# A change to a kernel

A Trainium2 kernel in raw Bass. Each change is traced through the code before it is run; then its result is given, and at the end why.

## The inputs

From the reference program:

~~~python
kernel_name = 'mk_seq_preln_d1_jaxref_r8_d16aee'
_drawn_inputs = setup_inputs
def setup_inputs(seed: int=0):
    np.random.seed(seed)
    _w = jnp.asarray
    def _L0_attn_setup():
        import jax, jax.numpy as jnp
        import numpy as np
        LN_EPS = 1e-05
        def _phi(x):
            return jax.nn.elu(x) + 1.0
        key = jax.random.key(seed)
        ks = jax.random.split(key, 5)
        B, N, D = (4, 1024, 128)
        s = 1.0 / np.sqrt(D)
        return {'H': jax.random.normal(ks[0], (B, N, D), dtype=jnp.float32), 'W_qkv': jax.random.normal(ks[1], (3 * D, D), dtype=jnp.float32) * s, 'b_qkv': jax.random.normal(ks[2], (3 * D,), dtype=jnp.float32) * 0.01, 'W_proj': jax.random.normal(ks[3], (D, D), dtype=jnp.float32) * s, 'b_proj': jax.random.normal(ks[4], (D,), dtype=jnp.float32) * 0.01, 'gamma': jnp.ones((D,), dtype=jnp.float32), 'beta': jnp.zeros((D,), dtype=jnp.float32)}
    _L0_attn_in = _L0_attn_setup()
    def _L0_ffn_setup():
        import jax, jax.numpy as jnp
        import numpy as np
        D_MODEL = 128
        HIDDEN = 512
        N_EXPERTS = 8
        TOP_K = 2
        key = jax.random.key(seed)
        k_x, k_r, k_w1, k_w2 = jax.random.split(key, 4)
        x = jax.random.normal(k_x, (2, 128, D_MODEL), dtype=jnp.float32)
        Wr = jax.random.normal(k_r, (D_MODEL, N_EXPERTS), dtype=jnp.float32) * 0.02
        W1 = jax.random.normal(k_w1, (N_EXPERTS, D_MODEL, HIDDEN), dtype=jnp.float32) * 0.02
        W2 = jax.random.normal(k_w2, (N_EXPERTS, HIDDEN, D_MODEL), dtype=jnp.float32) * 0.02
        return {'x': x, 'Wr': Wr, 'W1': W1, 'W2': W2}
    _L0_ffn_in = _L0_ffn_setup()
    _d = {'L0_attn_H': _L0_attn_in['H'], 'L0_attn_W_qkv': _L0_attn_in['W_qkv'], 'L0_attn_b_qkv': _L0_attn_in['b_qkv'], 'L0_attn_W_proj': _L0_attn_in['W_proj'], 'L0_attn_b_proj': _L0_attn_in['b_proj'], 'L0_attn_gamma': _L0_attn_in['gamma'], 'L0_attn_beta': _L0_attn_in['beta'], 'L0_ffn_Wr': _L0_ffn_in['Wr'], 'L0_ffn_W1': _L0_ffn_in['W1'], 'L0_ffn_W2': _L0_ffn_in['W2']}
    _x0 = _d['L0_attn_H']
    _d['L0_attn_H'] = jax.random.normal(jax.random.fold_in(jax.random.key(seed), 1), (16, 256, 128), dtype=_x0.dtype)
    del _x0
    return _d
def setup_inputs(seed=0):
    import zlib
    import numpy as np
    out = dict(_drawn_inputs(seed))
    spreads = {'L0_attn_gamma': (1.0, 0.2), 'L0_attn_beta': (0.0, 0.1)}
    factors = {'L0_ffn_Wr': 4.756, 'L0_ffn_W1': 4.547, 'L0_ffn_W2': 4.492}
    for name, (base, spread) in spreads.items():
        noise = np.random.default_rng([zlib.crc32(name.encode()), seed]).standard_normal(out[name].shape)
        drawn = base * np.exp(spread * noise) if base else spread * noise
        out[name] = jnp.asarray(drawn.astype(out[name].dtype))
    for name, factor in factors.items():
        out[name] = (out[name] * factor).astype(out[name].dtype)
    return out
~~~

## The kernel

This version passes the check below. Parts that the changes do not touch are left out, as marked.

~~~python
from contextlib import ExitStack
import concourse.bass as bass
from concourse import mybir
ALU = mybir.AluOpType
ACT = mybir.ActivationFunctionType
AX = mybir.AxisListType
F32 = mybir.dt.float32
F16 = mybir.dt.float16
BF16 = mybir.dt.bfloat16
I32 = mybir.dt.int32
P = 128
LN_EPS = 1e-5
DEN_MIN = 1e-6
NEG_HUGE = -3.0e38
class Item:
    def __init__(self, unroll, j, c, j_min=0):
        self.unroll, self.j, self.c = unroll, j, c
        self.n = unroll * j + c
        self.least = unroll * (j if isinstance(j, int) else j_min) + c
    def slot(self, k):
        return self.c % k
    def round(self):
        return self.j + self.c // self.unroll
    def least_round(self):
        return self.least // self.unroll
def build(nc, x, wqkv_t, b_all, wproj_t, gamma, beta, w_router, w1, w2, out):
    D = wproj_t.shape[0]
    TOK = x.shape[0] * x.shape[1] * x.shape[2] // D
    E = w_router.shape[1]
    HID = w1.shape[1] // E
    HEADS = 16
    HD = D // HEADS
    CH = HID // P
    TB = 2
    SEQ = TB * P
    NB = TOK // SEQ
    VW = D + HEADS
    UB = 4
    PT = 2 * TB
    REGION = TOK + P
    ROW = D + 4
    MEAN, RSTD, GATE, TOKEN = D, D + 1, D + 2, D + 3
    NT = TOK // P + E - 1
    UT = 6
    LAG_B, LAG_T = 8, 5
    assert D == P and NB % UB == 0 and HID % P == 0
    R = SEQ // HEADS
    assert R == HEADS == 16
    rows_dram = nc.dram_tensor("expert_rows", [E * REGION, ROW], F32, kind="Internal").ap()
    with ExitStack() as ctx:
        def sb(name, shape, dt=F32):
            return ctx.enter_context(nc.sbuf_tensor(name, shape, dt))
        def ps(name, shape):
            return ctx.enter_context(nc.psum_tensor(name, shape, F32))
        def sem(name):
            return ctx.enter_context(nc.semaphore(name))
# ... lines 57 to 66 left out
        bias_f = sb("bias_f", [P, 5 * D])
        bias_mean = sb("bias_mean", [P, 1])
        bias_r = sb("bias_r", [P, 5 * D])
        bias_s = sb("bias_s", [P, 5 * D])
        bias3 = sb("bias3", [P, 5 * D], BF16)
        bias_h = sb("bias_h", [P, 5 * D], BF16)
# ... lines 73 to 75 left out
        before = sb("before", [P, P], F16)
# ... lines 77 to 79 left out
        neg_half = sb("neg_half", [P, 3, TB])
        first_key = sb("first_key", [P, PT, E])
        token_no = sb("token_no", [P, NB * TB], I32)
# ... lines 83 to 87 left out
        pad_rows = sb("pad_rows", [P, ROW])
        x_sb = sb("x_sb", [P, NB, SEQ])
        stat1 = sb("stat1", [P, 2, TB, 6])
        moments = sb("moments", [P, 2, 3, TB, 2])
# ... lines 92 to 103 left out
        den = sb("den", [P, 2, TB, HEADS])
        rden = sb("rden", [P, 2, TB, HEADS])
# ... lines 106 to 110 left out
        rows = sb("rows", [P, UB, TB, ROW])
        stat3 = sb("stat3", [P, 2, TB, 6])
        logits = sb("logits", [P, PT, E])
        top1 = sb("top1", [P, PT])
# ... lines 115 to 117 left out
        chosen = sb("chosen", [P, PT, E], F16)
        rest = sb("rest", [P, PT, E])
        top2 = sb("top2", [P, PT])
        diff = sb("diff", [P, PT])
        gap = sb("gap", [P, PT])
        exp_gap = sb("exp_gap", [P, PT])
        gate_den = sb("gate_den", [P, PT])
        n_chosen = sb("n_chosen", [P, E])
        seen = sb("seen", [P, E], F16)
        pos_sel = sb("pos_sel", [P, PT, E])
        pos = sb("pos", [P, 2, PT], I32)
# ... lines 129 to 156 left out
        num_ps = bank[5][:, 0:TB * VW].rearrange("p (t c) -> p t c", t=TB)
# ... lines 158 to 165 left out
        S = {n: sem(n) for n in (
# ... lines 167 to 181 left out
        x_in = [sem(f"x_in{c}") for c in range(4)]
        rows_free = [sem(f"rows_free{h}") for h in range(UB)]
        got_in = [sem(f"got_in{h}") for h in range(UT)]
        out_done = [sem(f"out_done{h}") for h in range(UT)]
        X_CHUNKS = [(0, 1), (1, 2), (2, 4), (4, NB)]
        def pass_1(eng, step):
            def peeled(s):
                def at(lag):
                    return Item(UB, (s - lag) // UB, (s - lag) % UB) if 0 <= s - lag < NB else None
                step(s, at)
            first = 2 * UB
            for s in range(first):
                peeled(s)
            with eng.Fori(first // UB, NB // UB) as j:
                for u in range(UB):
                    step(u, lambda lag: Item(UB, j, u - lag, first // UB))
            for s in range(NB, NB + LAG_B):
                peeled(s)
        def pass_2(eng, step):
            def peeled(s):
                def at(lag):
                    return Item(UT, (s - lag) // UT, (s - lag) % UT) if 0 <= s - lag < NT else None
                step(at)
# ... lines 205 to 212 left out
        def pair(b):
            return UB // 2 * b.j + b.c // 2
        def span(b1, b5, b6):
            there = [k for k, b in enumerate((b1, b5, b6)) if b is not None]
            return (there[0], there[-1] + 1) if there else (0, 0)
        def u_count(b1, b5, b6):
            return next(b.n + lag for b, lag in ((b1, 1), (b5, 5), (b6, 6)) if b is not None)
        def x_tile(b, t):
            return x_sb[:, bass.ds(b.n, 1), t * D:t * D + D].rearrange("p a d -> p (a d)")
# ... lines 222 to 224 left out
            def load_x(c):
                lo, hi = X_CHUNKS[c]
                sp.dma_start(x_sb[:, lo:hi, :], x[:, lo:hi, :]).then_inc(x_in[c], 16)
# ... lines 228 to 239 left out
            def step(at):
                t = at(0)
                if t is not None:
                    row = sp.value_load(tile_row[0:1, bass.ds(t.n, 1)], min_val=0, max_val=E * REGION - P)
                    if t.least >= UT:
                        sp.wait_ge(S["done_ready"], t.n - UT + 1)
                    sp.dma_start(got[:, t.slot(UT), :], rows_dram[bass.ds(row, P), :])\
                      .then_inc(got_in[t.slot(UT)], 16)
# ... lines 248 to 251 left out
        def _(pool):
# ... lines 253 to 270 left out
            for m, pat in parts:
                g.affine_select(out=m, in_=m, compare_op=ALU.is_ge, fill=0.0, base=HD - 1,
                                pattern=[[-a, n] for a, n in pat], channel_multiplier=-1)\
                 .then_inc(S["pool_const"], 1)
            def more_constants():
                g.memset(before[:, :], 1.0).then_inc(S["mask_step"], 1)
                g.memset(upto[:, :, :], 1.0).then_inc(S["mask_step"], 1)
                pool.wait_ge(S["mask_step"], 7)
                g.affine_select(out=before[:, :], in_=before[:, :], compare_op=ALU.is_gt, fill=0.0, base=0,
                                pattern=[[1, P]], channel_multiplier=-1)
                g.affine_select(out=upto[:, :, :], in_=upto[:, :, :], compare_op=ALU.is_ge, fill=0.0,
                                base=0, pattern=[[1, E], [-1, E]], channel_multiplier=0)
                g.iota(first_key[:, :, :], pattern=[[0, PT], [-1, E]], base=E, channel_multiplier=0,
                       allow_small_or_imprecise_dtypes=True)
                g.iota(seen[:, :], pattern=[[REGION // P, E]], base=1, channel_multiplier=0,
                       allow_small_or_imprecise_dtypes=True)
                g.iota(token_no[:, :].rearrange("p (b t) -> p b t", t=TB), pattern=[[SEQ, NB], [1, TB]],
                       base=0, channel_multiplier=TB)
                g.iota(region_base[:, :], pattern=[[REGION, E]], base=P, channel_multiplier=0,
                       allow_small_or_imprecise_dtypes=True)
                g.iota(step_128[:, :, :], pattern=[[0, E], [P, TOK // P]], base=0, channel_multiplier=0,
                       allow_small_or_imprecise_dtypes=True)
                g.iota(tile_no[:, :], pattern=[[1, NT]], base=0, channel_multiplier=0,
                       allow_small_or_imprecise_dtypes=True)
                g.iota(tile_end[:, :], pattern=[[P, NT]], base=P, channel_multiplier=0,
                       allow_small_or_imprecise_dtypes=True).then_inc(S["pool_const"], 1)
            def write_padding():
                each = E // UB
                for h in range(UB):
                    g.dma_start(rows_dram.rearrange("(e r) c -> r e c", e=E)[0:P, each * h:each * (h + 1)],
                                pad_rows[:, :].unsqueeze(1).to_broadcast([P, each, ROW]))\
                     .then_inc(rows_free[h], 16)
            def scatter(b, last, tile):
                g.indirect_dma_start(
                    out=rows_dram, in_=rows[:, (b.c - (not last)) % UB, tile, :],
                    out_offset=bass.IndirectOffsetOnAxis(
                        ap=pos[:, (b.c // 2) % 2, TB * last + tile:TB * last + tile + 1], axis=0),
                    in_offset=None, bounds_check=E * REGION - 1, oob_is_err=False)\
                 .then_inc(rows_free[(b.c - (not last)) % UB], 16)
            def step(u, at):
                b1, b2, b5, b6, b7, b8 = at(1), at(2), at(5), at(6), at(7), at(8)
                going = next(((b, last) for b, last in ((b7, 0), (b8, 1))
                              if b is not None and b.c % 2 == 1), None)
                if going:
                    if not going[1]:
                        pool.wait_ge(S["pos_done"], pair(b7) + 1)
                        pool.wait_ge(S["row_tail_done"], b7.n + 1)
                        pool.sem_inc(S["passed_gate"], 1)
                    scatter(*going, 0)
                    scatter(*going, 1)
                lo, hi = span(b1, b5, b6)
                if lo < hi:
                    pool.wait_ge(S["eps_added"], u_count(b1, b5, b6))
                    w = moments[:, u % 2, lo:hi, :, 1]
                    g.tensor_tensor(w, w, neg_half[:, lo:hi, :], ALU.pow).then_inc(S["rstd_done"], 1)
                if b1 is not None and b1.least == 0:
                    write_padding()
                    more_constants()
                if b2 is not None:
                    h = b2.slot(2)
                    if b2.least == 0:
                        pool.wait_ge(S["affine_in"], 32)
                    pool.wait_ge(S["xx_done"], b2.n + 1)
                    g.tensor_tensor(resid[:, b2.slot(UB), :, :], xx[:, h, :, :],
                                    beta_b[:, :].unsqueeze(1).to_broadcast([P, TB, D]), ALU.add)\
                     .then_inc(S["resid_done"], 1)
                if b6 is not None:
                    g.tensor_copy(rows[:, b6.slot(UB), :, TOKEN].bitcast(I32),
                                  token_no[:, bass.ds(TB * b6.n, TB)])
                    pool.wait_ge(S["rstd_done"], u_count(b1, b5, b6))
                    pool.sem_inc(S["passed_gate"], 1)
                    g.tensor_copy(rows[:, b6.slot(UB), :, MEAN:MEAN + 2], moments[:, u % 2, 2, :, :])\
                     .then_inc(S["row_tail_done"], 1)
            pass_1(pool, step)
            def step(at):
                t = at(5)
                if t is not None:
                    pool.wait_ge(S["done_ready"], t.n + 1)
                    pool.sem_inc(S["passed_gate"], 1)
                    g.indirect_dma_start(
                        out=out, out_offset=bass.IndirectOffsetOnAxis(
                            ap=done_token[:, t.slot(UT):t.slot(UT) + 1], axis=0),
                        in_=done[:, t.slot(UT), :], in_offset=None, bounds_check=TOK - 1, oob_is_err=False).then_inc(out_done[t.slot(UT)], 16)
            pass_2(pool, step)
        @block.tensor
        def _(pe):
            t_ = nc.tensor
            pe.wait_ge(S["pool_const"], 2)
            def step(u, at):
                b1, b2, b3, b4, b5, b6 = at(1), at(2), at(3), at(4), at(5), at(6)
                closes = b6 is not None and b6.c % 2 == 1
                n = pair(b6) if closes else None
                if b3 is not None:
                    h = b3.slot(2)
                    pe.wait_ge(S["phik_done"], b3.n + 1)
                    pe.wait_ge(S["v_done"], b3.n + 1)
                    if closes:
# ... lines 368 to 463 left out
            def step(at):
                t3, t4, t5 = at(3), at(4), at(5)
                if t3 is not None:
                    h = t3.slot(2)
                    pe.wait_ge(S["got_n_done"], t3.n + 1)
                    t_.transpose(got_ps[h], got_n[:, h, :], ident[:, :]).then_inc(S["got_in_ps"], 1)
                if t4 is not None:
                    h = t4.slot(2)
                    pe.wait_ge(S["got_T_done"], t4.n + 1)
                    pe.wait_ge(S["w1_tile_done"], t4.n + 1)
                    for c in range(CH):
                        mm = t_.matmul(hid_ps[h][:, c, :], w1_tile[:, h, P * c:P * c + P], got_T[:, h, :],
                                       start=True, stop=True)
                    mm.then_inc(S["hid_in_ps"], 1)
                if t5 is not None:
                    h = t5.slot(2)
                    expert = pe.value_load(tile_expert[0:1, bass.ds(t5.n, 1)], min_val=0, max_val=E - 1)
                    pe.wait_ge(S["hid_done"], t5.n + 1)
                    if t5.least >= 2:
                        pe.wait_ge(S["done_ready"], t5.n - 1)
                    for c in range(CH):
                        mm = t_.matmul(y_ps[h], hid[:, h, c, :], w2_sb[:, bass.ds(expert * HID + P * c, P)],
                                       start=c == 0, stop=c == CH - 1)
                    mm.then_inc(S["y_in_ps"], 1)
# ... lines 488 to 494 left out
            def step(u, at):
                b1, b2, b4, b5, b6 = at(1), at(2), at(4), at(5), at(6)
                if b2 is not None:
                    h = b2.slot(2)
                    for t in range(TB):
                        i = a.activation(xx[:, h, t, :], x_tile(b2, t), ACT.Identity,
                                         bias=nb1[:, h, t:t + 1], scale=rp1[:, h, t:t + 1])
                    i.then_inc(S["xx_done"], 1)
                if b2 is not None:
                    h = b2.slot(2)
                    act.wait_ge(S["kv_in_ps"], b2.n + 1)
                    a.copy(v_sb[:, h, :, 0:D], kv_ps[:, :, D:2 * D]).then_inc(S["v_done"], 1)
                if b4 is not None:
                    act.wait_ge(S["attnT_in_ps"], b4.n + 1)
                    a.copy(attnT[:, b4.slot(2), :], attnT_ps).then_inc(S["attnT_done"], 1)
                if b2 is not None:
                    h = b2.slot(2)
                    a.activation(exp_k[:, h, :, :], kv_ps[:, :, 0:D], ACT.Exp, bias=-1.0).then_inc(S["expk_done"], 1)
                    act.wait_ge(S["q_in_ps"], b2.n + 1)
                    a.activation(exp_q[:, h, :], q_ps, ACT.Exp, bias=-1.0).then_inc(S["expq_done"], 1)
                if b5 is not None:
                    act.wait_ge(S["x1T_in_ps"], b5.n + 1)
                    a.copy(x1T[:, b5.slot(2), :], x1T_ps).then_inc(S["x1T_done"], 1)
                if b1 is not None:
                    h = b1.slot(2)
                    act.wait_ge(S["nb1_done"], b1.n + 1)
                    for t in range(TB):
                        i = a.activation(xn[:, h, t, :], x_tile(b1, t), ACT.Identity,
                                         bias=nb1[:, h, t:t + 1], scale=moments[:, u % 2, 0, t, 1:2])
                    i.then_inc(S["xn_done"], 1)
                if b6 is not None and b6.c % 2 == 1:
                    act.wait_ge(S["gap_done"], pair(b6) + 1)
                    a.activation(exp_gap[:, :], gap[:, :], ACT.Exp).then_inc(S["exp_gap_done"], 1)
                if b4 is not None:
                    h = b4.slot(2)
                    act.wait_ge(S["proj_in_ps"], b4.n + 1)
                    for t in range(TB):
                        i = a.activation(squares[:, h, t, :], proj_ps[h][:, t, 0, :], ACT.Square, scale=D ** -0.5,
                                         accum_out=moments[:, (u + 1) % 2, 1, t, 1:2])
                    i.then_inc(S["moments2_done"], 1)
                if b1 is not None:
                    act.wait_ge(S["xnT_in_ps"], b1.n + 1)
                    a.copy(xnT[:, b1.slot(2), :], xnT_ps).then_inc(S["xnT_done"], 1)
            pass_1(act, step)
            def step(at):
                t3, t5 = at(3), at(5)
                if t5 is not None:
                    h = t5.slot(2)
                    act.wait_ge(S["hid_in_ps"], t5.n + 1)
                    a.activation(hid[:, h, :, :], hid_ps[h], ACT.Gelu).then_inc(S["hid_done"], 1)
                if t3 is not None:
                    h = t3.slot(2)
                    act.wait_ge(S["got_in_ps"], t3.n + 1)
                    a.copy(got_T[:, h, :], got_ps[h]).then_inc(S["got_T_done"], 1)
            pass_2(act, step)
        @block.vector
        def _(dve):
            v = nc.vector
            v.memset(bias3[:, :], 0.0).then_inc(S["bias_step"], 1)
            v.memset(ones_b[:, :], 1.0)
            v.memset(ones_h[:, :], 1.0)
            v.memset(v_sb[:, :, :, D:VW], 1.0)
            ROWS = slice(0, 65)
            def split_bias(lo, hi, name, at_step, ready, by):
                v.tensor_copy(bias3[0:1, lo:hi], bias_f[0:1, lo:hi])
                v.tensor_copy(bias_h[ROWS, lo:hi], bias_f[ROWS, lo:hi]).then_inc(S[name], 1)
                dve.wait_ge(S[name], at_step + 1)
                v.tensor_tensor(bias_r[ROWS, lo:hi], bias_f[ROWS, lo:hi], bias_h[ROWS, lo:hi], ALU.subtract)\
                 .then_inc(S[name], 1)
                dve.wait_ge(S[name], at_step + 2)
                v.tensor_copy(bias_m[64:65, lo:hi], bias_r[64:65, lo:hi]).then_inc(S[name], 1)
                v.tensor_copy(bias3[32:33, lo:hi], bias_r[32:33, lo:hi])
                dve.wait_ge(S[name], at_step + 3)
                v.tensor_tensor(bias_s[64:65, lo:hi], bias_r[64:65, lo:hi], bias_m[64:65, lo:hi], ALU.subtract)\
                 .then_inc(S[name], 1)
                dve.wait_ge(S[name], at_step + 4)
                v.tensor_copy(bias3[64:65, lo:hi], bias_s[64:65, lo:hi]).then_inc(S[ready], by)
            def prepare_biases():
                dve.wait_ge(S["bias_in"], 16)
                dve.wait_ge(S["bias_step"], 1)
                v.tensor_scalar_add(bias_f[ROWS, 0:2 * D], bias_f[ROWS, 0:2 * D], 1.0).then_inc(S["bias_step"], 1)
                dve.wait_ge(S["bias_step"], 2)
                split_bias(0, 3 * D, "bias_step", 2, "dve_const", 2)
            def prepare_projection():
                dve.wait_ge(S["affine_in"], 32)
                dve.wait_ge(S["weights_in"], 48)
                v.tensor_reduce(wproj_mean[:, :], wproj[:, :], AX.X, ALU.add)
                v.tensor_reduce(bias_mean[ROWS, :], bias_f[ROWS, 3 * D:4 * D], AX.X, ALU.add).then_inc(S["proj_step"], 1)
                dve.wait_ge(S["router_mean_in_ps"], 1)
                v.tensor_tensor(wr_c[:, :], wr[:, :], wr_mean_ps, ALU.subtract).then_inc(S["router_const"], 1)
                dve.wait_ge(S["proj_step"], 1)
                v.tensor_scalar_mul(wproj_mean[:, :], wproj_mean[:, :], 1.0 / D)
                v.tensor_scalar_mul(bias_mean[ROWS, :], bias_mean[ROWS, :], 1.0 / D).then_inc(S["proj_step"], 1)
                dve.wait_ge(S["proj_step"], 2)
                v.scalar_tensor_tensor(bias_f[ROWS, 4 * D:5 * D], bias_f[ROWS, 3 * D:4 * D],
                                       bias_mean[ROWS, 0:1], gamma_b[ROWS, :], ALU.subtract, ALU.mult)
                v.tensor_scalar(bias_f[ROWS, 3 * D:4 * D], bias_f[ROWS, 3 * D:4 * D],
                                bias_mean[ROWS, 0:1], None, ALU.subtract).then_inc(S["proj_step"], 1)
                v.tensor_scalar(wproj2[:, 0, :], wproj[:, :], wproj_mean[:, 0:1], None, ALU.subtract)
                v.scalar_tensor_tensor(wproj2[:, 1, :], wproj[:, :], wproj_mean[:, 0:1], gamma_b[:, :],
                                       ALU.subtract, ALU.mult).then_inc(S["proj_const"], 1)
                dve.wait_ge(S["proj_step"], 3)
                split_bias(3 * D, 5 * D, "proj_step", 3, "proj_const", 1)
            def stats(tag, b, out_stat, src):
                for t in range(TB):
                    i = v.bn_stats(out_stat[:, b.slot(2), t, :], src(t))
                i.then_inc(S[f"stats{tag}_done"], 1)
            def aggregate(tag, b, out_mv, stat):
                dve.wait_ge(S[f"stats{tag}_done"], b.n + 1)
                dve.sem_inc(S["passed_gate"], 1)
                for t in range(TB):
                    i = v.bn_aggr(out_mv(t), stat[:, b.slot(2), t, :])
                i.then_inc(S[f"moments{tag}_done"], 1)
            def per_expert(a):
                return a[:, :].unsqueeze(2).to_broadcast([P, PT, E])
            def step(u, at):
# ... lines 611 to 614 left out
                if closes:
                    dve.wait_ge(S["logits_in_ps"], b6.n + 1)
                    v.tensor_copy(logits[:, :, :], logit_ps).then_inc(S["logits_read"], 1)
                if closes:
                    dve.wait_ge(S["logits_read"], n + 1)
                    v.tensor_reduce(top1[:, :], logits[:, :, :], AX.X, ALU.max).then_inc(S["top1_done"], 1)
                lo, hi = span(b1, b5, b6)
                if lo < hi:
# ... lines 623 to 627 left out
                        dve.wait_ge(S["moments3_done"], b6.n + 1)
                    w = moments[:, u % 2, lo:hi, :, 1]
                    v.tensor_scalar_add(w, w, LN_EPS).then_inc(S["eps_added"], 1)
                if b4 is not None:
                    h = b4.slot(2)
                    dve.wait_ge(S["rden_done"], b4.n + 1)
                    v.tensor_tensor(attn[:, h, :, :].rearrange("p d (t g) -> p t g d", t=TB),
                                    num_ps[:, :, 0:D].rearrange("p t (g d) -> p t g d", g=HEADS),
                                    rden[:, h, :, :].unsqueeze(3).to_broadcast([P, TB, HEADS, HD]),
                                    ALU.mult).then_inc(S["attn_done"], 1)
                if b0 is not None:
                    if isinstance(b0.n, int):
                        for c, (first, _) in enumerate(X_CHUNKS):
                            if b0.n == first:
                                dve.wait_ge(x_in[c], 16)
                    stats(1, b0, stat1, lambda t: x_tile(b0, t))
                if closes:
                    dve.wait_ge(S["top1_done"], n + 1)
                    v.tensor_tensor(is_top[:, :, :], logits[:, :, :], per_expert(top1), ALU.is_equal)\
# ... lines 647 to 652 left out
                if closes:
                    if b6.least == 1:
                        dve.wait_ge(S["pool_const"], 5)
                    dve.wait_ge(S["is_top_done"], n + 1)
                    v.tensor_tensor(key[:, :, :], is_top[:, :, :], first_key[:, :, :], ALU.mult)\
                     .then_inc(S["key_done"], 1)
                if b3 is not None:
                    h = b3.slot(2)
                    if b3.least == 0:
                        dve.wait_ge(S["pool_const"], 4)
                    dve.wait_ge(S["sum_in_ps"], b3.n + 1)
                    v.tensor_tensor(kv_sb[:, h, :], sum_ps, head_mask[:, :], ALU.mult)\
                     .then_inc(S["kvsum_done"], 1)
                if closes:
                    dve.wait_ge(S["key_done"], n + 1)
                    v.tensor_reduce(top_key[:, :], key[:, :, :], AX.X, ALU.max).then_inc(S["top_key_done"], 1)
                if closes:
                    dve.wait_ge(S["top_key_done"], n + 1)
                    v.tensor_tensor(chosen[:, :, :], key[:, :, :], per_expert(top_key), ALU.is_equal)\
                     .then_inc(S["chosen_done"], 1)
                if b0 is not None:
                    aggregate(1, b0, lambda t: moments[:, (u + 1) % 2, 0, t, :], stat1)
                if b5 is not None:
                    dve.wait_ge(S["rstd_done"], u_count(b1, b5, b6))
                    dve.wait_ge(S["resid_done"], b5.n + 1)
                    dve.wait_ge(rows_free[b5.slot(UB)], 16 * (1 + TB * b5.round()))
                    for t in range(TB):
                        i = v.scalar_tensor_tensor(rows[:, b5.slot(UB), t, 0:D], proj_ps[b5.slot(2)][:, t, 1, :],
                                                   moments[:, u % 2, 1, t, 1:2], resid[:, b5.slot(UB), t, :],
                                                   ALU.mult, ALU.add)
                    i.then_inc(S["x1_done"], 1)
                if closes:
                    dve.wait_ge(S["chosen_done"], n + 1)
                    v.scalar_tensor_tensor(rest[:, :, :], chosen[:, :, :], NEG_HUGE, logits[:, :, :],
                                           ALU.mult, ALU.add).then_inc(S["rest_done"], 1)
                if closes:
                    v.tensor_reduce(n_chosen[:, :], chosen[:, :, :].rearrange("p t e -> p e t"), AX.X, ALU.add)\
                     .then_inc(S["n_chosen_done"], 1)
                if b1 is not None:
                    h = b1.slot(2)
                    dve.wait_ge(S["rstd_done"], u_count(b1, b5, b6))
                    v.scalar_tensor_tensor(nb1[:, h, :], moments[:, u % 2, 0, :, 0], -1.0,
                                           moments[:, u % 2, 0, :, 1], ALU.mult, ALU.mult)
                    v.tensor_scalar_add(rp1[:, h, :], moments[:, u % 2, 0, :, 1], 1.0).then_inc(S["nb1_done"], 1)
                if closes:
                    dve.wait_ge(S["rest_done"], n + 1)
                    v.tensor_reduce(top2[:, :], rest[:, :, :], AX.X, ALU.max).then_inc(S["top2_done"], 1)
                if closes:
                    dve.wait_ge(S["top2_done"], n + 1)
                    v.tensor_tensor(diff[:, :], top2[:, :], top1[:, :], ALU.subtract).then_inc(S["diff_done"], 1)
                if b2 is not None:
                    h = b2.slot(2)
                    dve.wait_ge(S["expk_done"], b2.n + 1)
                    v.scalar_tensor_tensor(phi_k[:, h, :, :], exp_k[:, h, :, :], 1.0, kv_ps[:, :, 0:D],
                                           ALU.min, ALU.max).then_inc(S["phik_done"], 1)
                if closes:
                    dve.wait_ge(S["row_tail_done"], b6.n + 1)
                    dve.wait_ge(S["diff_done"], n + 1)
                    v.tensor_tensor(gap[:, :].rearrange("p (b t) -> p b t", b=2),
                                    diff[:, :].rearrange("p (b t) -> p b t", b=2),
                                    rows[:, 2 * half:2 * half + 2, :, RSTD], ALU.mult).then_inc(S["gap_done"], 1)
                if b3 is not None:
                    h = b3.slot(2)
                    dve.wait_ge(S["num_in_ps"], b3.n + 1)
                    v.tensor_scalar_max(den[:, h, :, :], num_ps[:, :, D:VW], DEN_MIN).then_inc(S["den_done"], 1)
                if closes:
                    dve.wait_ge(S["ranks_in_ps"], n + 1)
                    v.tensor_tensor(pos_sel[:, :, :], rank_ps, chosen[:, :, :], ALU.mult)\
                     .then_inc(S["pos_sel_done"], 1)
                if closes:
                    dve.wait_ge(S["n_chosen_done"], n + 1)
                    v.tensor_tensor(seen[:, :], seen[:, :], n_chosen[:, :], ALU.add).then_inc(S["seen_done"], 1)
                if b2 is not None:
                    h = b2.slot(2)
                    dve.wait_ge(S["expq_done"], b2.n + 1)
                    v.scalar_tensor_tensor(phi_q[:, h, :].rearrange("p (c r) -> p r c", r=R),
                                           exp_q[:, h, :].rearrange("p (r c) -> p r c", r=R), 1.0,
                                           q_ps.rearrange("p (r c) -> p r c", r=R), ALU.min, ALU.max)\
                     .then_inc(S["phiq_done"], 1)
                if closes:
                    dve.wait_ge(S["pos_sel_done"], n + 1)
                    with nc.allow_low_precision("row numbers are whole and below 2^24"):
                        v.tensor_reduce(pos[:, half, :], pos_sel[:, :, :], AX.X, ALU.add)
                if b5 is not None:
                    dve.wait_ge(S["x1_done"], b5.n + 1)
                    stats(3, b5, stat3, lambda t: rows[:, b5.slot(UB), t, 0:D])
                if closes:
                    dve.wait_ge(S["exp_gap_done"], n + 1)
                    v.tensor_scalar_add(gate_den[:, :], exp_gap[:, :], 1.0).then_inc(S["gate_den_done"], 1)
                if b3 is not None:
                    h = b3.slot(2)
                    dve.wait_ge(S["den_done"], b3.n + 1)
                    v.reciprocal(rden[:, h, :, :], den[:, h, :, :]).then_inc(S["rden_done"], 1)
                if b5 is not None:
                    aggregate(3, b5, lambda t: moments[:, (u + 1) % 2, 2, t, :], stat3)
                if closes:
                    dve.wait_ge(S["gate_den_done"], n + 1)
                    v.reciprocal(rows[:, 2 * half:2 * half + 2, :, GATE],
                                 gate_den[:, :].rearrange("p (b t) -> p b t", b=2)).then_inc(S["pos_done"], 1)
                if b0 is not None and b0.least == 0:
                    prepare_biases()
                if b1 is not None and b1.least == 0:
                    prepare_projection()
            pass_1(dve, step)
            count = [0]
            def link(ins):
                count[0] += 1
                ins.then_inc(S["table_step"], 1)
                dve.wait_ge(S["table_step"], count[0])
# ... lines 762 to 784 left out
            def step(at):
                t2, t3, t5 = at(2), at(3), at(5)
                if t3 is not None:
                    h = t3.slot(2)
                    expert = dve.value_load(tile_expert[0:1, bass.ds(t3.n, 1)], min_val=0, max_val=E - 1)
                    if t3.least >= 2:
                        dve.wait_ge(S["hid_in_ps"], t3.n - 1)
                    v.tensor_copy(w1_tile[:, h, :], w1_sb[:, bass.ds(expert * HID, HID)])\
                     .then_inc(S["w1_tile_done"], 1)
                if t2 is not None:
                    h = t2.slot(2)
                    s = t2.slot(UT)
                    dve.wait_ge(got_in[s], 16 * (t2.round() + 1))
                    if t2.least >= 2:
                        dve.wait_ge(S["got_in_ps"], t2.n - 1)
                    v.tensor_scalar(got_n[:, h, :], got[:, s, 0:D], got[:, s, MEAN:MEAN + 1],
                                    got[:, s, RSTD:RSTD + 1], ALU.subtract, ALU.mult).then_inc(S["got_n_done"], 1)
                if t5 is not None:
                    h = t5.slot(2)
                    s = t5.slot(UT)
                    dve.wait_ge(S["y_in_ps"], t5.n + 1)
                    if t5.least >= UT:
                        dve.wait_ge(out_done[s], 16 * t5.round())
                    v.tensor_copy(done_token[:, s:s + 1], got[:, s, TOKEN:TOKEN + 1].bitcast(I32))
                    v.scalar_tensor_tensor(done[:, s, :], y_ps[h], got[:, s, GATE:GATE + 1], got[:, s, 0:D],
                                           ALU.mult, ALU.add).then_inc(S["done_ready"], 1)
            pass_2(dve, step)
def kernel(L0_attn_H, L0_attn_W_qkv, L0_attn_b_qkv, L0_attn_W_proj, L0_attn_b_proj, L0_attn_gamma,
# ... lines 813 to 816 left out
    H = np.asarray(L0_attn_H)
    B, N, D = H.shape
    W1, W2 = np.asarray(L0_ffn_W1), np.asarray(L0_ffn_W2)
    E, _, HID = W1.shape
# ... lines 821 to 837 left out
    args = [nc.dram_tensor(k, a.shape, F32, kind="ExternalInput").ap() for k, a in arrays.items()]
    args.append(nc.dram_tensor("out", [B * N, D], F32, kind="ExternalOutput").ap())
# ... lines 840 to 843 left out
~~~

## The check

Each version is built for the chip and then run in the instruction-level simulator with its race detector on. The run must end, and the outputs must be finite and agree with the reference within bounds. A version can fail by a data race, a semaphore race, a deadlock, NaN or inf, wrong values, a read of memory that it has not written, or a refusal by the build. The simulator fills memory that was never written with NaN and refuses most reads of bytes that still belong to an earlier tile. The race detector takes semaphore waits and drains, with what follows from them, as order. Queue order serves between TensorE's matmuls and transposes, except in the row-tile case below; on another engine it does not order a compute instruction's write after an earlier compute instruction's read, whatever the distance. It also counts as data races, when nothing orders them, two engines on one PSUM bank and 32-partition quadrant, reads included; two matmuls from different row tiles of one tiling mode into one bank and quadrant; and two Pool instructions in which different Q7 cores both read or both write the same 16 partitions, the cores being counted from each operand's start partition. A wait on an engine's compute instruction covers its earlier compute instructions. Most reads of SBUF or PSUM bytes last written under another tensor's name are refused, padding included.

## Change 1, to the kernel above

~~~diff
--- before.py
+++ after.py
@@ -294,12 +294,11 @@
                        allow_small_or_imprecise_dtypes=True)
                 g.iota(tile_end[:, :], pattern=[[P, NT]], base=P, channel_multiplier=0,
                        allow_small_or_imprecise_dtypes=True).then_inc(S["pool_const"], 1)
-            def write_padding():
+            def write_padding(h):
                 each = E // UB
-                for h in range(UB):
-                    g.dma_start(rows_dram.rearrange("(e r) c -> r e c", e=E)[0:P, each * h:each * (h + 1)],
-                                pad_rows[:, :].unsqueeze(1).to_broadcast([P, each, ROW]))\
-                     .then_inc(rows_free[h], 16)
+                g.dma_start(rows_dram.rearrange("(e r) c -> r e c", e=E)[0:P, each * h:each * (h + 1)],
+                            pad_rows[:, :].unsqueeze(1).to_broadcast([P, each, ROW]))\
+                 .then_inc(rows_free[h], 16)
             def scatter(b, last, tile):
                 g.indirect_dma_start(
                     out=rows_dram, in_=rows[:, (b.c - (not last)) % UB, tile, :],
@@ -309,6 +308,24 @@
                  .then_inc(rows_free[(b.c - (not last)) % UB], 16)
             def step(u, at):
                 b1, b2, b5, b6, b7, b8 = at(1), at(2), at(5), at(6), at(7), at(8)
+                lo, hi = span(b1, b5, b6)
+                if lo < hi:
+                    pool.wait_ge(S["eps_added"], u_count(b1, b5, b6))
+                    w = moments[:, u % 2, lo:hi, :, 1]
+                    g.tensor_tensor(w, w, neg_half[:, lo:hi, :], ALU.pow).then_inc(S["rstd_done"], 1)
+                if b1 is not None and b1.least < UB:
+                    write_padding(b1.least)
+                if b1 is not None and b1.least == UB:
+                    more_constants()
+                if b6 is not None:
+                    if b6.least == 0:
+                        pool.wait_ge(S["pool_const"], 5)
+                    g.tensor_copy(rows[:, b6.slot(UB), :, TOKEN].bitcast(I32),
+                                  token_no[:, bass.ds(TB * b6.n, TB)])
+                    pool.wait_ge(S["rstd_done"], u_count(b1, b5, b6))
+                    pool.sem_inc(S["passed_gate"], 1)
+                    g.tensor_copy(rows[:, b6.slot(UB), :, MEAN:MEAN + 2], moments[:, u % 2, 2, :, :])\
+                     .then_inc(S["row_tail_done"], 1)
                 going = next(((b, last) for b, last in ((b7, 0), (b8, 1))
                               if b is not None and b.c % 2 == 1), None)
                 if going:
@@ -318,14 +335,6 @@
                         pool.sem_inc(S["passed_gate"], 1)
                     scatter(*going, 0)
                     scatter(*going, 1)
-                lo, hi = span(b1, b5, b6)
-                if lo < hi:
-                    pool.wait_ge(S["eps_added"], u_count(b1, b5, b6))
-                    w = moments[:, u % 2, lo:hi, :, 1]
-                    g.tensor_tensor(w, w, neg_half[:, lo:hi, :], ALU.pow).then_inc(S["rstd_done"], 1)
-                if b1 is not None and b1.least == 0:
-                    write_padding()
-                    more_constants()
                 if b2 is not None:
                     h = b2.slot(2)
                     if b2.least == 0:
@@ -334,13 +343,6 @@
                     g.tensor_tensor(resid[:, b2.slot(UB), :, :], xx[:, h, :, :],
                                     beta_b[:, :].unsqueeze(1).to_broadcast([P, TB, D]), ALU.add)\
                      .then_inc(S["resid_done"], 1)
-                if b6 is not None:
-                    g.tensor_copy(rows[:, b6.slot(UB), :, TOKEN].bitcast(I32),
-                                  token_no[:, bass.ds(TB * b6.n, TB)])
-                    pool.wait_ge(S["rstd_done"], u_count(b1, b5, b6))
-                    pool.sem_inc(S["passed_gate"], 1)
-                    g.tensor_copy(rows[:, b6.slot(UB), :, MEAN:MEAN + 2], moments[:, u % 2, 2, :, :])\
-                     .then_inc(S["row_tail_done"], 1)
             pass_1(pool, step)
             def step(at):
                 t = at(5)
@@ -555,18 +557,19 @@
             v.memset(ones_h[:, :], 1.0)
             v.memset(v_sb[:, :, :, D:VW], 1.0)
             ROWS = slice(0, 65)
-            def split_bias(lo, hi, name, at_step, ready, by):
-                v.tensor_copy(bias3[0:1, lo:hi], bias_f[0:1, lo:hi])
+            def split_high(lo, hi, name, at_step):
                 v.tensor_copy(bias_h[ROWS, lo:hi], bias_f[ROWS, lo:hi]).then_inc(S[name], 1)
                 dve.wait_ge(S[name], at_step + 1)
                 v.tensor_tensor(bias_r[ROWS, lo:hi], bias_f[ROWS, lo:hi], bias_h[ROWS, lo:hi], ALU.subtract)\
                  .then_inc(S[name], 1)
+            def split_low(lo, hi, name, at_step, ready, by):
                 dve.wait_ge(S[name], at_step + 2)
                 v.tensor_copy(bias_m[64:65, lo:hi], bias_r[64:65, lo:hi]).then_inc(S[name], 1)
-                v.tensor_copy(bias3[32:33, lo:hi], bias_r[32:33, lo:hi])
+                v.tensor_copy(bias3[0:1, lo:hi], bias_h[0:1, lo:hi])
                 dve.wait_ge(S[name], at_step + 3)
                 v.tensor_tensor(bias_s[64:65, lo:hi], bias_r[64:65, lo:hi], bias_m[64:65, lo:hi], ALU.subtract)\
                  .then_inc(S[name], 1)
+                v.tensor_copy(bias3[32:33, lo:hi], bias_r[32:33, lo:hi])
                 dve.wait_ge(S[name], at_step + 4)
                 v.tensor_copy(bias3[64:65, lo:hi], bias_s[64:65, lo:hi]).then_inc(S[ready], by)
             def prepare_biases():
@@ -574,7 +577,9 @@
                 dve.wait_ge(S["bias_step"], 1)
                 v.tensor_scalar_add(bias_f[ROWS, 0:2 * D], bias_f[ROWS, 0:2 * D], 1.0).then_inc(S["bias_step"], 1)
                 dve.wait_ge(S["bias_step"], 2)
-                split_bias(0, 3 * D, "bias_step", 2, "dve_const", 2)
+                split_high(0, 3 * D, "bias_step", 2)
+            def finish_biases():
+                split_low(0, 3 * D, "bias_step", 2, "dve_const", 2)
             def prepare_projection():
                 dve.wait_ge(S["affine_in"], 32)
                 dve.wait_ge(S["weights_in"], 48)
@@ -594,7 +599,8 @@
                 v.scalar_tensor_tensor(wproj2[:, 1, :], wproj[:, :], wproj_mean[:, 0:1], gamma_b[:, :],
                                        ALU.subtract, ALU.mult).then_inc(S["proj_const"], 1)
                 dve.wait_ge(S["proj_step"], 3)
-                split_bias(3 * D, 5 * D, "proj_step", 3, "proj_const", 1)
+                split_high(3 * D, 5 * D, "proj_step", 3)
+                split_low(3 * D, 5 * D, "proj_step", 3, "proj_const", 1)
             def stats(tag, b, out_stat, src):
                 for t in range(TB):
                     i = v.bn_stats(out_stat[:, b.slot(2), t, :], src(t))
@@ -628,6 +634,8 @@
                         dve.wait_ge(S["moments3_done"], b6.n + 1)
                     w = moments[:, u % 2, lo:hi, :, 1]
                     v.tensor_scalar_add(w, w, LN_EPS).then_inc(S["eps_added"], 1)
+                if b1 is not None and b1.least == 0:
+                    prepare_biases()
                 if b4 is not None:
                     h = b4.slot(2)
                     dve.wait_ge(S["rden_done"], b4.n + 1)
@@ -635,12 +643,6 @@
                                     num_ps[:, :, 0:D].rearrange("p t (g d) -> p t g d", g=HEADS),
                                     rden[:, h, :, :].unsqueeze(3).to_broadcast([P, TB, HEADS, HD]),
                                     ALU.mult).then_inc(S["attn_done"], 1)
-                if b0 is not None:
-                    if isinstance(b0.n, int):
-                        for c, (first, _) in enumerate(X_CHUNKS):
-                            if b0.n == first:
-                                dve.wait_ge(x_in[c], 16)
-                    stats(1, b0, stat1, lambda t: x_tile(b0, t))
                 if closes:
                     dve.wait_ge(S["top1_done"], n + 1)
                     v.tensor_tensor(is_top[:, :, :], logits[:, :, :], per_expert(top1), ALU.is_equal)\
@@ -666,12 +668,20 @@
                 if closes:
                     dve.wait_ge(S["key_done"], n + 1)
                     v.tensor_reduce(top_key[:, :], key[:, :, :], AX.X, ALU.max).then_inc(S["top_key_done"], 1)
+                if b0 is not None:
+                    if isinstance(b0.n, int):
+                        for c, (first, _) in enumerate(X_CHUNKS):
+                            if b0.n == first:
+                                dve.wait_ge(x_in[c], 16)
+                    stats(1, b0, stat1, lambda t: x_tile(b0, t))
                 if closes:
                     dve.wait_ge(S["top_key_done"], n + 1)
                     v.tensor_tensor(chosen[:, :, :], key[:, :, :], per_expert(top_key), ALU.is_equal)\
                      .then_inc(S["chosen_done"], 1)
-                if b0 is not None:
-                    aggregate(1, b0, lambda t: moments[:, (u + 1) % 2, 0, t, :], stat1)
+                if closes:
+                    dve.wait_ge(S["chosen_done"], n + 1)
+                    v.scalar_tensor_tensor(rest[:, :, :], chosen[:, :, :], NEG_HUGE, logits[:, :, :],
+                                           ALU.mult, ALU.add).then_inc(S["rest_done"], 1)
                 if b5 is not None:
                     dve.wait_ge(S["rstd_done"], u_count(b1, b5, b6))
                     dve.wait_ge(S["resid_done"], b5.n + 1)
@@ -681,40 +691,47 @@
                                                    moments[:, u % 2, 1, t, 1:2], resid[:, b5.slot(UB), t, :],
                                                    ALU.mult, ALU.add)
                     i.then_inc(S["x1_done"], 1)
-                if closes:
-                    dve.wait_ge(S["chosen_done"], n + 1)
-                    v.scalar_tensor_tensor(rest[:, :, :], chosen[:, :, :], NEG_HUGE, logits[:, :, :],
-                                           ALU.mult, ALU.add).then_inc(S["rest_done"], 1)
+                if b3 is not None:
+                    h = b3.slot(2)
+                    dve.wait_ge(S["num_in_ps"], b3.n + 1)
+                    v.tensor_scalar_max(den[:, h, :, :], num_ps[:, :, D:VW], DEN_MIN).then_inc(S["den_done"], 1)
+                if closes:
+                    dve.wait_ge(S["rest_done"], n + 1)
+                    v.tensor_reduce(top2[:, :], rest[:, :, :], AX.X, ALU.max).then_inc(S["top2_done"], 1)
                 if closes:
                     v.tensor_reduce(n_chosen[:, :], chosen[:, :, :].rearrange("p t e -> p e t"), AX.X, ALU.add)\
                      .then_inc(S["n_chosen_done"], 1)
+                if closes:
+                    dve.wait_ge(S["top2_done"], n + 1)
+                    v.tensor_tensor(diff[:, :], top2[:, :], top1[:, :], ALU.subtract).then_inc(S["diff_done"], 1)
+                if b0 is not None:
+                    aggregate(1, b0, lambda t: moments[:, (u + 1) % 2, 0, t, :], stat1)
                 if b1 is not None:
                     h = b1.slot(2)
                     dve.wait_ge(S["rstd_done"], u_count(b1, b5, b6))
                     v.scalar_tensor_tensor(nb1[:, h, :], moments[:, u % 2, 0, :, 0], -1.0,
                                            moments[:, u % 2, 0, :, 1], ALU.mult, ALU.mult)
                     v.tensor_scalar_add(rp1[:, h, :], moments[:, u % 2, 0, :, 1], 1.0).then_inc(S["nb1_done"], 1)
-                if closes:
-                    dve.wait_ge(S["rest_done"], n + 1)
-                    v.tensor_reduce(top2[:, :], rest[:, :, :], AX.X, ALU.max).then_inc(S["top2_done"], 1)
-                if closes:
-                    dve.wait_ge(S["top2_done"], n + 1)
-                    v.tensor_tensor(diff[:, :], top2[:, :], top1[:, :], ALU.subtract).then_inc(S["diff_done"], 1)
+                    if b1.least == 0:
+                        finish_biases()
+                if b5 is not None:
+                    dve.wait_ge(S["x1_done"], b5.n + 1)
+                    stats(3, b5, stat3, lambda t: rows[:, b5.slot(UB), t, 0:D])
+                if closes:
+                    dve.wait_ge(S["row_tail_done"], b6.n + 1)
+                    dve.wait_ge(S["diff_done"], n + 1)
+                    v.tensor_tensor(gap[:, :].rearrange("p (b t) -> p b t", b=2),
+                                    diff[:, :].rearrange("p (b t) -> p b t", b=2),
+                                    rows[:, 2 * half:2 * half + 2, :, RSTD], ALU.mult).then_inc(S["gap_done"], 1)
                 if b2 is not None:
                     h = b2.slot(2)
                     dve.wait_ge(S["expk_done"], b2.n + 1)
                     v.scalar_tensor_tensor(phi_k[:, h, :, :], exp_k[:, h, :, :], 1.0, kv_ps[:, :, 0:D],
                                            ALU.min, ALU.max).then_inc(S["phik_done"], 1)
-                if closes:
-                    dve.wait_ge(S["row_tail_done"], b6.n + 1)
-                    dve.wait_ge(S["diff_done"], n + 1)
-                    v.tensor_tensor(gap[:, :].rearrange("p (b t) -> p b t", b=2),
-                                    diff[:, :].rearrange("p (b t) -> p b t", b=2),
-                                    rows[:, 2 * half:2 * half + 2, :, RSTD], ALU.mult).then_inc(S["gap_done"], 1)
                 if b3 is not None:
                     h = b3.slot(2)
-                    dve.wait_ge(S["num_in_ps"], b3.n + 1)
-                    v.tensor_scalar_max(den[:, h, :, :], num_ps[:, :, D:VW], DEN_MIN).then_inc(S["den_done"], 1)
+                    dve.wait_ge(S["den_done"], b3.n + 1)
+                    v.reciprocal(rden[:, h, :, :], den[:, h, :, :]).then_inc(S["rden_done"], 1)
                 if closes:
                     dve.wait_ge(S["ranks_in_ps"], n + 1)
                     v.tensor_tensor(pos_sel[:, :, :], rank_ps, chosen[:, :, :], ALU.mult)\
@@ -722,6 +739,13 @@
                 if closes:
                     dve.wait_ge(S["n_chosen_done"], n + 1)
                     v.tensor_tensor(seen[:, :], seen[:, :], n_chosen[:, :], ALU.add).then_inc(S["seen_done"], 1)
+                if closes:
+                    dve.wait_ge(S["pos_sel_done"], n + 1)
+                    with nc.allow_low_precision("row numbers are whole and below 2^24"):
+                        v.tensor_reduce(pos[:, half, :], pos_sel[:, :, :], AX.X, ALU.add)
+                if closes:
+                    dve.wait_ge(S["exp_gap_done"], n + 1)
+                    v.tensor_scalar_add(gate_den[:, :], exp_gap[:, :], 1.0).then_inc(S["gate_den_done"], 1)
                 if b2 is not None:
                     h = b2.slot(2)
                     dve.wait_ge(S["expq_done"], b2.n + 1)
@@ -730,27 +754,11 @@
                                            q_ps.rearrange("p (r c) -> p r c", r=R), ALU.min, ALU.max)\
                      .then_inc(S["phiq_done"], 1)
                 if closes:
-                    dve.wait_ge(S["pos_sel_done"], n + 1)
-                    with nc.allow_low_precision("row numbers are whole and below 2^24"):
-                        v.tensor_reduce(pos[:, half, :], pos_sel[:, :, :], AX.X, ALU.add)
-                if b5 is not None:
-                    dve.wait_ge(S["x1_done"], b5.n + 1)
-                    stats(3, b5, stat3, lambda t: rows[:, b5.slot(UB), t, 0:D])
-                if closes:
-                    dve.wait_ge(S["exp_gap_done"], n + 1)
-                    v.tensor_scalar_add(gate_den[:, :], exp_gap[:, :], 1.0).then_inc(S["gate_den_done"], 1)
-                if b3 is not None:
-                    h = b3.slot(2)
-                    dve.wait_ge(S["den_done"], b3.n + 1)
-                    v.reciprocal(rden[:, h, :, :], den[:, h, :, :]).then_inc(S["rden_done"], 1)
-                if b5 is not None:
-                    aggregate(3, b5, lambda t: moments[:, (u + 1) % 2, 2, t, :], stat3)
-                if closes:
                     dve.wait_ge(S["gate_den_done"], n + 1)
                     v.reciprocal(rows[:, 2 * half:2 * half + 2, :, GATE],
                                  gate_den[:, :].rearrange("p (b t) -> p b t", b=2)).then_inc(S["pos_done"], 1)
-                if b0 is not None and b0.least == 0:
-                    prepare_biases()
+                if b5 is not None:
+                    aggregate(3, b5, lambda t: moments[:, (u + 1) % 2, 2, t, :], stat3)
                 if b1 is not None and b1.least == 0:
                     prepare_projection()
             pass_1(dve, step)
~~~

### Trace

1. The hunks, in order.
- `write_padding(h)` issues one DMA into `rows_dram`, adding 16 to `rows_free[h]`.
- The Pool step puts the in-place pow, the padding, the constants and the b6 tail before the scatters. Padding runs at `b1.least < UB`, `more_constants` at `b1.least == UB`, and b6 gains a `pool_const` 5 wait.
- The old Pool positions are removed.
- `split_bias` becomes `split_high` and `split_low`. `bias3[0:1]` now comes from `bias_h`, and the row 32 copy moves down.
- `prepare_biases` and `finish_biases` move into DVE step 1.
- DVE `stats(1)`, `aggregate(1)`, `rest`, `den`, `top2`, `diff`, `stats(3)`, `gap`, `rden`, `pos`, `gate_den`, `phi_q` and `aggregate(3)` change places.

2. Padding trips. At s = 1, 2, 3, 4, `b1.least` is 0, 1, 2, 3, so h = 0..3 are issued once each. At s = 5 it is 4 and `more_constants` runs. In the Fori, the least for lag 1 is 8 + u - 1, at least 7, so neither test holds inside the loop or afterwards. The four destinations are distinct expert ranges, `each` = 2.

3. Does a slot get used before its padding lands? DVE block h waits `rows_free[h] >= 16` at step h + 5, and Pool issues that DMA at step h + 1. Block h is scattered at step h + 8, behind `pos_done`, which follows that DVE wait. At round 1 the wait is 16*(1+2) = 48: one padding and two scatters. No other increment can fill it.

4. Late constants. `token_no` is read first at s = 6 (b6 = 0), after `pool.wait_ge(S["pool_const"], 5)`. The iota block ends in that increment and was issued at s = 5, so the self-wait can be met. DVE reads `first_key` at s = 7 after its own wait for 5; `seen` follows later. A PE use of `before` after `chosen_done` inherits that wait. The PE lines are left out, so any direct early PE wait for 5 is not visible. DVE's `pool_const` 4 wait for `head_mask` at s = 3 is fed by the masks made before the steps.

5. Pool tail ahead of the scatters. Scatter at step s takes block s-8: for s = 8, b7.n = 1 gives slot 0; for s = 9, b8.n = 1 gives slot 1. The tail at s = 8 writes slot 2, and at s = 9 slot 3. These never equal the scatter slot. Does the tail overwrite a slot still being read by the old occupant's DMA? At s = 10 the tail writes slot 0 for block 4; block 0 was scattered at s = 8. DVE waited `rows_free[0] >= 48` at step 9 (b5 = 4), and Pool's tail follows `eps_added` 10, issued by DVE after that. That closes it. Scatter still waits `pos_done` and `row_tail_done` for its pair, both made at step s-1.

6. Could Pool and DVE wait on each other? In a closing step DVE needs `rstd_done` s and `row_tail_done` b6.n+1. Pool gives both after `eps_added` s, which DVE issues near the step's start. The scatter's wait now comes after them, so Pool's contribution arrives no later. `resid` for b2 is now last and is needed only three steps on. Its slot was last read by x1 at step s-1, covered by `eps_added` s.

7. Biases. Counts on `bias_step`: memset 1, add 2, `bias_h` 3, `bias_r` 4; `split_low` waits 2+2 = 4, `bias_m` 5, `bias_s` 6, wait 6, then `dve_const` by 2. The projection runs at base 3: 4, 5, 6, 7, with matching waits. `bias_h[0:1]` is BF16 of `bias_f[0:1]`, the same value the direct copy gave, and its write is behind the wait for at_step+1. The row 32 copy reads a waited `bias_r` and precedes the final increment on DVE. Between step 0 and `finish_biases`, DVE needs x chunks, `bias_in` and `rstd_done` 1; Pool's first pow needs only `eps_added` 1. `finish_biases` precedes `prepare_projection`'s `router_mean_in_ps` wait, as before.

8. `moments`. `aggregate(1)` writes half (s+1)%2, entry 0, last read by ACT's xn at s-1. It is now later than it was, behind more DVE waits. At s = 3 `sum_in_ps` 1 comes after v and PE's earlier queue. The next eps step consumes `moments1_done`. `aggregate(3)` writes entry 2, read by Pool's tail at s-1; DVE already waited `rstd_done` s, a later Pool instruction. Both halves stay separate from this step's pow.

9. Routing chain on DVE at a closing step. `chosen_done` precedes `rest`, `rest_done` precedes `top2`, `top2_done` precedes `diff`, and `diff_done` plus `row_tail_done` precede `gap`. `n_chosen_done` precedes `seen`, still after the `ranks_in_ps` wait, so PE has finished reading `seen`. `pos` is written before the `pos_done` instruction. Its half was last used by blocks s-11 and s-10, whose `rows_free` waits are in DVE steps s-2 and s-1. Single buffers such as `n_chosen`, `rest` and `gate_den` are rewritten two steps later, after waits on later DVE increments. The Trainium skill says a same-engine read after a write needs a semaphore; each pair here has one.

10. Is `exp_gap_done` before `phi_q` a cycle? ACT reaches `exp_gap` after exp_k, exp_q, x1T of b5 and xn of b1. Those need `x1_done` and `nb1_done`, both earlier on DVE, and no printed ACT line needs this step's `phi_q` or `phi_k`. PE consumes these at b3, one step later. `stats(3)` follows its `x1_done` wait. No cycle in the printed lines.

11. `den` before `nb1`. DVE now waits `num_in_ps` b3.n+1 before `nb1_done` is issued. If PE issued num after the transpose fed by xn of b1, the loop would be DVE, PE, ACT, DVE. The PE body is partly left out. What is printed starts the step with b3, whose inputs are `phik_done`, `v_done` and `kvsum_done`-type products, all available before `den`. No printed line forms the loop.

12. PSUM. `den` still reads `num_ps` only after `num_in_ps`, `phi_k` after `expk_done`, `phi_q` after `expq_done`. Attn at the next step waits `rden_done`. The Trainium skill puts collisions per bank and quadrant; `den` moves earlier behind the same producer wait, and `phi_q` moves later behind the same one. Bank sharing by left-out tensors is not visible.

13. `nb1[h]` is rewritten two steps after its first write. ACT's xx read at step s-1 precedes its v copy, which PE waits before `sum_in_ps`, and DVE waits that before `nb1`. This is closed.

14. Weighing: no printed access is left unordered, and every count matches. The riskiest new access is the early tail write into `rows`, closed by the `eps_added` wait behind DVE's `rows_free` wait. The remaining doubt is a deadlock through the PE order around num. The forecast is a pass.

Verdict before the run: it passes the check (chance of passing: 80 in 100).

### Result

The version passed the check.

## Why change 1 passed

A near version failed with a data race:

~~~text
RaceCondition: Single-core race (core 0)
READ(token_no) without proper synchronization with prior op WRITE(token_no) which is Pool instruction #35, but this READ is only synchronized with Pool instructions through #30.
Prior Instruction I-481 :  PL Iota out=[dt.int32@token_no_set:[[32, 128], [1, 32]]] pattern=[[256, 16], [1, 2]] base=0 channel_multiplier=2 
Current Instruction I-490 :  PL TensorCopy out=[dt.int32@rows_set+131:[[1056, 128], [132, 2]]] in=[dt.int32@token_no_set:[[32, 128], [1, 2]]] 
~~~

From that version to this one:

~~~diff
--- before.py
+++ after.py
@@ -319,4 +319,6 @@
                     more_constants()
                 if b6 is not None:
+                    if b6.least == 0:
+                        pool.wait_ge(S["pool_const"], 5)
                     g.tensor_copy(rows[:, b6.slot(UB), :, TOKEN].bitcast(I32),
                                   token_no[:, bass.ds(TB * b6.n, TB)])
~~~

The weak place is the new home of `more_constants()`. The old kernel ran it at `b1.least == 0`, step 1. Later Pool instructions then raised `rstd_done`, DVE waited on them, and Pool's `eps_added` wait brought that order back well before `token_no` was read at step 6.

The change builds the constants at `b1.least == UB`, step 5, after that step's pow. At step 6 the `eps_added` wait carries back DVE's `rstd_done` wait of step 5, which covers the pow but not the iotas behind it. The tail's own `rstd_done` wait for step 6 comes after the `token_no` copy.

The near version's message shows exactly this gap. The iota is Pool #35, and the read is ordered only through #30. Counting back over `seen`, `first_key` and the two `affine_select` instructions, #30 is the `upto` memset. It is likely covered by `pool.wait_ge(S["mask_step"], 7)`.

The added `pool.wait_ge(S["pool_const"], 5)` waits on the last iota, whose increment also covers the earlier Pool instructions. Block 0 is the first reader, so one wait is enough.

The trace in hindsight. The forecast was right. Step 4 decided it: it found the first read at s = 6 and named the `pool_const` 5 wait, with the increment issued at s = 5. It did not say why the wait was needed, namely that the `eps_added` chain stops before the iotas. Step 14 ranked the early tail write into `rows` as riskier, though the near version broke on `token_no`.



Step 8 left the guard for `aggregate(1)` against ACT's xn read vague. Steps 4, 11 and 12 touched left-out lines: a direct PE wait, the PE order around num, and bank sharing. The result settles these doubts for the simulated run: no deadlock and no reported race. It settles nothing about the chip.

To carry over. When one-time setup moves to a later step, recheck its first reader on the same Pool queue: find which Pool instruction the returning semaphore chain really covers, and whether the setup was issued after it.
